# A change to a kernel

A Trainium2 kernel in Tile. Each change is traced through the code before it is run; then its result is given, and at the end why.

## The inputs

From the reference program:

~~~python
kernel_name = 'mk_gps_d2_gnn_r16_b4cb25'
~~~

The reference program's inputs, by name, type and shape:

~~~text
x: float32 [6250, 256]
src: int32 [106250]
dst: int32 [106250]
L0_gnn_W: float32 [256, 8, 32]
L0_gnn_att_src: float32 [8, 32]
L0_gnn_att_dst: float32 [8, 32]
L0_gnn_bias: float32 [256]
L0_mix_Wqkv: float32 [768, 256]
L0_mix_ln1_g: float32 [256]
L0_mix_ln1_b: float32 [256]
L0_mix_W1: float32 [256, 256]
L0_mix_b1: float32 [256]
L0_mix_W2: float32 [256, 256]
L0_mix_b2: float32 [256]
L0_mix_ln2_g: float32 [256]
L0_mix_ln2_b: float32 [256]
L0_ffn_router_w: float32 [8, 256]
L0_ffn_w1: float32 [8, 256, 256]
L0_ffn_b1: float32 [8, 256]
L0_ffn_w2: float32 [8, 256, 256]
L0_ffn_b2: float32 [8, 256]
L1_gnn_W1: float32 [4, 64, 256]
L1_gnn_a1: float32 [4, 128]
L1_gnn_W2: float32 [256, 256]
L1_gnn_a2: float32 [512]
L1_mix_W_qkv: float32 [256, 768]
L1_mix_b_qkv: float32 [768]
L1_mix_W_out: float32 [256, 256]
L1_mix_b_out: float32 [256]
L1_ffn_W1: float32 [256, 1024]
L1_ffn_b1: float32 [1024]
L1_ffn_Wg: float32 [1024, 8]
L1_ffn_bg: float32 [8]
L1_ffn_Wd: float32 [8, 1024, 256]
L1_ffn_bd: float32 [8, 256]
~~~

## The kernel

This version passes the check below. Parts that the changes do not touch are left out, as marked.

~~~python
import math
from contextlib import ExitStack
import concourse.bass as bass
import concourse.tile as tile
from concourse import mybir
from concourse._compat import with_exitstack
from concourse.masks import make_identity
F32 = mybir.dt.float32
F32R = mybir.dt.float32r
BF = mybir.dt.bfloat16
I32 = mybir.dt.int32
AF = mybir.ActivationFunctionType
ALU = mybir.AluOpType
AX = mybir.AxisListType
PSUM = bass.MemoryType.PSUM
DRAM = bass.MemoryType.DRAM
P = 128
N = 6250
D = 256
E = 106250
NB = 49
NP = NB * P
BL = N - (NB - 1) * P
NT = 18
NPC = 3
NH = NT // NPC
CAP = NT * P
# ... lines 28 to 40 stand in the diff
def ap_of(ap, offset, dims):
# ... lines 42 to 67 stand in the diff
def gps_kernel(ctx, tc, I, out, dbg=None):
    nc = tc.nc
    V, S_, G, TE, SP = nc.vector, nc.scalar, nc.gpsimd, nc.tensor, nc.sync
    dram = ctx.enter_context(tc.tile_pool(name="dram", bufs=1, space=DRAM))
    const = ctx.enter_context(tc.tile_pool(name="const", bufs=1))
    ps = ctx.enter_context(tc.tile_pool(name="ps", bufs=1, space=PSUM))
    def bank(tag):
        return ps.tile([P, 512], F32, tag=tag, bufs={"agg": 2, "at": 2, "sm": 1, "mm": 3}[tag], name=tag)
    ident = const.tile([P, P], F32, name="ident")
    make_identity(nc, ident)
    iota_row = const.tile([P, P], F32, name="iota_row")
    iota_col = const.tile([P, 1], F32, name="iota_col")
    ones = const.tile([P, P], F32, name="ones")
    V.memset(ones[:], 1.0)
# ... lines 82 to 87 stand in the diff
    rel = const.tile([P, NB, NT], BF, name="rel")
    iota_bf = const.tile([P, P], BF, name="iota_bf")
    rfm = const.tile([P, NB, NT], BF, name="rfm")
    rbm = const.tile([P, NB, NT], BF, name="rbm")
    fm = const.tile([P, NB, NT], BF, name="fm")
    lm = const.tile([P, NB, NT], BF, name="lm")
    adp0 = const.tile([P, NB, 24], BF, name="adp0")
    adp1 = const.tile([P, NB, 12], BF, name="adp1")
    adp2 = const.tile([P, NB, 3], BF, name="adp2")
    mv0 = const.tile([P, NB, 2], F32, name="mv0")
    rs0 = const.tile([P, NB], F32, name="rs0")
    nm0 = const.tile([P, NB], F32, name="nm0")
    relT = dram.tile([NB, NT, P], BF, name="relT")
    rmask = dram.tile([2, NB, P], F32, name="rmask")
    dcopy = dram.tile([P, EC], I32, name="dcopy")
    table0 = dram.tile([2 * NP, TW], F32, name="table0")
    table1 = dram.tile([2 * NP, TW], F32, name="table1")
# ... lines 105 to 126 stand in the diff
    def mm3(o, ah, al, bh, bl, start, stop):
        TE.matmul(o, ah, bh, start=start, stop=False)
        TE.matmul(o, ah, bl, start=False, stop=False)
        TE.matmul(o, al, bh, start=False, stop=stop)
    def stats(mv, x, n):
        st = sp.tile([P, CM, 6], F32, tag="bnst", bufs=2, name="bnst")
        for j in range(n):
            V.bn_stats(out=st[:, j, :], in_=x[:, j, :])
            V.bn_aggr(out=mv[:, j, :], in_=st[:, j, :])
    def rstd_of(r, nm, mv):
        S_.activation(r, mv[:, :, 1], AF.Sqrt, bias=eps5[:])
        V.reciprocal(r, r)
        V.scalar_tensor_tensor(nm, mv[:, :, 0], -1.0, r, op0=ALU.mult, op1=ALU.mult)
    def normed(o, x, r, nm, n):
        for j in range(n):
            S_.activation(o[:, j, :], x[:, j, :], AF.Identity, bias=nm[:, j:j + 1], scale=r[:, j:j + 1])
    def layernorm(o, x, n):
        mv = sp.tile([P, CM, 2], F32, tag="mv", bufs=2, name="mv")
# ... lines 145 to 148 left out
    def bcast_row(pool, name, src, width, q=None):
# ... lines 150 to 156 left out
    def kd(ap):
        return ap.rearrange("(k p) n -> p k n", p=P)
    def load_kd(pool, name, src, n, tag=None):
        t = pool.tile([P, 2, n], F32, tag=tag or name, name=name)
        SP.dma_start(t[:], kd(src))
        return t
    def split_w(pool, name, t, n):
        hi = pool.tile([P, 2, n], F32R, tag=name + "h", bufs=1, name=name + "h")
        lo = pool.tile([P, 2, n], F32R, tag=name + "l", bufs=1, name=name + "l")
# ... lines 166 to 172 left out
    def transp(pool, name, xt, n, bufs=1, w=None):
        w = w or (CW if n > 1 else P)
        hi = pool.tile([P, 2, w], F32R, tag=name + "h", bufs=bufs, name=name + "h")
        lo = pool.tile([P, 2, w], F32R, tag=name + "l", bufs=bufs, name=name + "l")
        for k in range(2):
            pt_ = bank("mm")
            for j in range(n):
                TE.transpose(pt_[:, j * P:(j + 1) * P], xt[:, j, k * P:(k + 1) * P], ident[:])
            split(hi[:, k, :n * P], lo[:, k, :n * P], pt_[:, :n * P])
        return hi, lo
    def rows_of(ap, b0, n):
        return ap[b0 * P:(b0 + n) * P, :].rearrange("(j p) f -> p j f", p=P)
    def load_nodes(t, src, b0, n):
        if b0 + n == NB and src is I["x"]:
            V.memset(t[:, n - 1, :], 0.0)
            SP.dma_start(t[:BL, n - 1, :], src[(NB - 1) * P:N, :])
            n -= 1
        if n:
# ... lines 191 to 197 stand in the diff
        l = t_("lg")
        m = t_("lm1", 1)
        V.tensor_reduce(out=m, in_=pl, axis=AX.X, op=ALU.max)
        V.tensor_tensor(out=l, in0=pl, in1=m.to_broadcast(sh), op=ALU.subtract)
        S_.activation(l, l, AF.Exp)
        s = t_("ls", 1)
        V.tensor_reduce(out=s, in_=l, axis=AX.X, op=ALU.add)
# ... lines 205 to 233 stand in the diff
        G.iota(ir[:], pattern=[[1, P]], base=0, channel_multiplier=0)
        V.tensor_copy(iota_row[:], ir[:])
        V.tensor_copy(iota_bf[:], ir[:])
# ... lines 237 to 242 stand in the diff
        SP.dma_start(dcopy[:], ap_of(dst_p, 1, [[EC, P], [1, EC]]))
        d0f = pp.tile([P, 1], F32, name="d0f")
        V.tensor_copy(d0f[:], d0[:])
        thr = pp.tile([P, P], F32, name="thr")
        V.tensor_scalar(thr[:], iota_row[:], float(P), None, op0=ALU.mult)
# ... lines 248 to 256 left out
        G.indirect_dma_start(out=drow[:], out_offset=None, in_=dcopy[:],
                             in_offset=bass.IndirectOffsetOnAxis(ap=qi[:, 0:1], axis=0))
# ... lines 259 to 263 left out
        V.tensor_reduce(out=cnt[:], in_=drf[:], axis=AX.X, op=ALU.add)
        ptr = pp.tile([P, 1], F32, name="ptr")
        V.scalar_tensor_tensor(ptr[:], q[:], float(EC), cnt[:], op0=ALU.mult, op1=ALU.add)
        pt_ = bank("sm")
# ... lines 268 to 286 left out
        end = pp.tile([P, NB], F32, name="end")
# ... lines 288 to 322 left out
    GB = 7
# ... lines 324 to 328 left out
        node = pp.tile([P, GB], F32, tag="node", bufs=2, name="node")
# ... lines 330 to 332 left out
        V.tensor_tensor(out=srcx[:, bs, :], in0=srcr[:, bs, :], in1=kp.to_broadcast([P, GB, NT]), op=ALU.mult)
        x_ = pp.tile([P, GB], F32, tag="x_", bufs=2, name="x_")
        V.scalar_tensor_tensor(x_[:], ov[:], float(NP), on[:], op0=ALU.mult, op1=ALU.add)
        V.tensor_tensor(out=srcx[:, bs, 0], in0=srcx[:, bs, 0], in1=x_[:], op=ALU.add)
        df = pp.tile([P, GB, NT + 2], F32, tag="df", bufs=1, name="df")
        V.tensor_tensor(out=df[:], in0=dsth[:, bs, :], in1=kp.to_broadcast([P, GB, NT + 2]), op=ALU.mult)
        V.tensor_tensor(out=df[:], in0=df[:], in1=ov[:, :, None].to_broadcast([P, GB, NT + 2]), op=ALU.subtract)
# ... lines 340 to 343 left out
        cur = df[:, :, 1:NT + 1]
# ... lines 345 to 399 left out
        V.tensor_reduce(out=ad, in_=pad[:, :NT * 3 * H].rearrange("p (t k h) -> p h t k", t=NT, k=3),
                        axis=AX.X, op=ALU.add)
# ... lines 402 to 404 left out
        sh = [P, H, NT]
# ... lines 406 to 410 left out
        V.scalar_tensor_tensor(e, e, slope, e, op0=ALU.mult, op1=ALU.max)
# ... lines 412 to 425 left out
        V.tensor_tensor_scan(f2, rf2, e2, NEG, op0=ALU.add, op1=ALU.max)
# ... lines 427 to 438 left out
        V.tensor_tensor(out=f, in0=f, in1=bk, op=ALU.max)
        V.tensor_tensor(out=bk, in0=fm[:, b:b + 1, :].to_broadcast(sh),
                        in1=pb[:, 0:H, None].to_broadcast(sh), op=ALU.add)
        V.tensor_tensor(out=f, in0=f, in1=bk, op=ALU.max)
        V.tensor_tensor(out=bk, in0=lm[:, b:b + 1, :].to_broadcast(sh),
                        in1=pb[:, H:2 * H, None].to_broadcast(sh), op=ALU.add)
        V.tensor_tensor(out=f, in0=f, in1=bk, op=ALU.max)
# ... lines 446 to 457 left out
        hs = slice(h * NH, (h + 1) * NH)
        s = gp.tile([P, NH, P], F32, tag="s", bufs=3, name="s")
        V.tensor_tensor(out=s[:], in0=iota_bf[:, None, :].to_broadcast([P, NH, P]),
                        in1=rel[:, b, hs, None].to_broadcast([P, NH, P]), op=ALU.is_equal)
# ... lines 462 to 471 left out
    def put_ad(adp, b, pst, c0, H):
        t = sp.tile([P, 8], F32, tag="adr", bufs=2, name="adr")[:, :H]
        V.tensor_copy(adp[:, b, 0:H], pst[:, c0:c0 + H])
        V.tensor_sub(t, pst[:, c0:c0 + H], adp[:, b, 0:H])
        V.tensor_copy(adp[:, b, H:2 * H], t)
        V.tensor_sub(t, t, adp[:, b, H:2 * H])
        V.tensor_copy(adp[:, b, 2 * H:3 * H], t)
    def overfull(table, adp, H, slope, den):
        with tc.tile_pool(name="ov", bufs=1) as op:
            def t_(tag, w, dt=F32):
                return op.tile([P, w], dt, tag=tag, name=tag)
# ... lines 483 to 556 left out
    def attention(table, adp, H, slope, done, filler, budget):
        rows = {b: gat_gather(table, b) for b in range(AHEAD)}
        pes = {0: gat_exp(0, H, slope, rows[0], gat_pre(adp, 0, H))}
        for b in range(NB):
            part = budget(b) / (NPC + 1)
            if b + AHEAD < NB:
                rows[b + AHEAD] = gat_gather(table, b + AHEAD)
            filler.run(part)
            if b + 1 < NB:
                pes[b + 1] = gat_exp(b + 1, H, slope, rows[b + 1], gat_pre(adp, b + 1, H))
            pa = bank("agg")
            pe = pes.pop(b)
            r = rows.pop(b)
            for h in range(NPC):
                gat_piece(b, h, H, r[h], pe, pa)
                filler.run(part)
            done(b, pa)
    fl = Filler()
# ... lines 575 to 582 left out
    wt = pro.tile([P, 2, 272], F32, tag="wld", bufs=1, name="wt")
# ... lines 584 to 591 left out
        wt = pro.tile([P, 2, 272], F32, tag="wld", bufs=1, name="wkv")
# ... lines 593 to 603 left out
    for ci in range(NC):
        b0, n = chunks[ci]
        normed(xs[:, b0:b0 + n], xs[:, b0:b0 + n], rs0[:, b0:b0 + n], nm0[:, b0:b0 + n], n)
        xh, xl = transp(pro, "pxt", xs[:, b0:b0 + n], n, 2)
# ... lines 608 to 614 left out
            ht = pro.tile([P, 264], F32, tag="ht", bufs=2, name="ht")
# ... lines 616 to 643 left out
    with tc.tile_pool(name="w0", bufs=1, reuse_waits="tile") as wp, \
            tc.tile_pool(name="g0", bufs=1, reuse_waits="tile") as gp:
        tw_cm = tc.tile_pool(name="tw0", bufs=2, reuse_waits="tile")
        tw = tw_cm.__enter__()
        qh, ql = split_w(wp, "q", load_kd(tw, "wq", I["L0_mix_WqT"], D, "wld")[:], D)
        m1h, m1l = split_w(wp, "m1", load_kd(tw, "wm1", I["L0_mix_W1T"], D, "wld")[:], D)
        m2 = load_kd(wp, "wm2", I["L0_mix_W2T"], D)
# ... lines 651 to 653 left out
        be1 = bcast_row(wp, "be1", I["L0_mix_ln1_b"], D)
        g2 = bcast_row(wp, "g2", I["L0_mix_ln2_g"], D)
# ... lines 656 to 672 stand in the diff
        fold(tw, wt[:, :, 260:264], wt, bcast_row(tw, "att_d", I["L1_gnn_a1d"], D), 4)
        z1h, z1l = split_w(wp, "z1", wt[:, :, :264], 264)
        tw_cm.__exit__(None, None, None)
        dp_cm = tc.tile_pool(name="d0", bufs=1, reuse_waits="tile")
        dp = dp_cm.__enter__()
        accs = {}
        def mix0(ci):
            b0, n = chunks[ci]
            nt = n * P
            x = dp.tile([P, CM, D], F32, tag="cx", bufs=3, name="cx")
            accs[ci] = x
            load_nodes(x, I["x"], b0, n)
            xn = dp.tile([P, CM, D], F32, tag="cxn", name="cxn")
# ... lines 686 to 694 left out
                ex = dp.tile([P, CW], F32, tag="he", bufs=2, name="exq")
# ... lines 696 to 728 left out
            for j in range(n):
                py = bank("mm")
                for k in range(2):
                    TE.matmul(py[:, :D], hm[:, k, j * P:(j + 1) * P], m2[:, k, :], start=(k == 0), stop=(k == 1))
                V.tensor_add(u[:, j, :], u[:, j, :], py[:, :D])
                yield .9
            layernorm(u, u, n)
            V.tensor_mul(u[:, :n], u[:, :n], bc(g2, n))
            V.tensor_add(u[:, :n], u[:, :n], bc(be2, n))
# ... lines 738 to 744 stand in the diff
            V.tensor_scalar(rd[:], pa[:, D:D + 8], 1e-16, None, op0=ALU.add)
            V.reciprocal(rd[:], rd[:])
            t = dp.tile([P, D], F32, tag="gt", bufs=2, name="gt")
            V.tensor_tensor(out=t[:].rearrange("p (h d) -> p h d", h=8),
                            in0=pa[:, :D].rearrange("p (h d) -> p h d", h=8),
                            in1=rd[:, :, None].to_broadcast([P, 8, 32]), op=ALU.mult)
# ... lines 751 to 829 stand in the diff
    with tc.tile_pool(name="w1", bufs=1, reuse_waits="tile") as wp, \
            tc.tile_pool(name="g1", bufs=1, reuse_waits="tile") as gp:
        tw_cm = tc.tile_pool(name="tw1", bufs=2, reuse_waits="tile")
        tw = tw_cm.__enter__()
        wt = tw.tile([P, 2, 272], F32, tag="wld", bufs=1, name="wt2")
        SP.dma_start(wt[:, :, :D], kd(I["L1_gnn_W2T"]))
# ... lines 836 to 853 left out
        V.tensor_reduce(out=mb[:, 0:1], in_=bk[:], axis=AX.X, op=ALU.add)
# ... lines 855 to 857 left out
        V.tensor_reduce(out=mb[:, 1:2], in_=bq_r[:], axis=AX.X, op=ALU.add)
# ... lines 859 to 877 left out
        po = bank("mm")
# ... lines 879 to 883 left out
        dp = dp_cm.__enter__()
# ... lines 885 to 890 left out
            x = dp.tile([P, CM, D], F32, tag="cx", bufs=2, name="cx1")
            SP.dma_start(x[:, :n], rows_of(xmid, b0, n))
            xn = dp.tile([P, CM, D], F32, tag="cxn", bufs=1, name="cxn1")
# ... lines 894 to 1020 left out
        for ci in range(NC):
            fl.add(mix1(ci))
        attention(table1, adp1, 4, 0.01, gat1_done, fl, lambda b: 9.0)
        fl.drain()
# ... lines 1025 to 1027 left out
    with tc.tile_pool(name="w2", bufs=1, reuse_waits="tile") as wp, \
            tc.tile_pool(name="g2", bufs=1, reuse_waits="tile") as gp:
        dp_cm = tc.tile_pool(name="d2", bufs=1, reuse_waits="tile")
        dp = dp_cm.__enter__()
        f1h = wp.tile([P, 2, 1024], F32R, name="f1h")
        f1l = wp.tile([P, 2, 1024], F32R, name="f1l")
        for q_ in range(4):
            t = dp.tile([P, 2, D], F32, tag="hf", name="fwl")
            SP.dma_start(t[:], kd(I["L1_ffn_W1"])[:, :, q_ * D:(q_ + 1) * D])
            split(f1h[:, :, q_ * D:(q_ + 1) * D], f1l[:, :, q_ * D:(q_ + 1) * D], t[:])
        fb1 = col_vec(wp, "fb1", I["L1_ffn_b1"], 8)
# ... lines 1039 to 1070 stand in the diff
            acc = accs[ci]
            rd = sp.tile([P, 8], F32, tag="rd", bufs=2, name="rd2")
            V.tensor_scalar(rd[:, :1], pa[:, 257:258], 1e-30, None, op0=ALU.max)
# ... lines 1074 to 1081 stand in the diff
            for m in range(8):
                ph_ = bank("mm")
                ms = slice(m * P, (m + 1) * P)
                for k in range(2):
                    mm3(ph_[:, :nt], f1h[:, k, ms], f1l[:, k, ms], xh[:, k, :nt], xl[:, k, :nt], k == 0, k == 1)
                S_.activation(h[:, m, :nt], ph_[:, :nt], AF.Gelu, bias=fb1[:, m:m + 1])
                yield .33 * nt / P
        def gate(ci):
# ... lines 1090 to 1217 stand in the diff
                    yield 3.6 if i < n - 1 else -3.6
# ... lines 1219 to 1232 stand in the diff
        dp_cm.__exit__(None, None, None)
def layout(a):
# ... lines 1235 to 1241 left out
    src, dst = a["src"], a["dst"]
# ... lines 1243 to 1271 left out
~~~

## The check

Each version is built for the chip and then run in the instruction-level simulator with its race detector on. The run must end, and the outputs must be finite and agree with the reference within bounds. A version can fail by a data race, a semaphore race, a deadlock, NaN or inf, wrong values, a read of memory that it has not written, or a refusal by the build. The simulator fills memory that was never written with NaN and refuses most reads of bytes that still belong to an earlier tile. Tile gives a tile its slot at its first write; tiles of one tag take their slots in the order in which the code first writes them, while other ready work may be reordered; a deadlock over slots is found when the kernel is built.

## Change 1, to the kernel above

~~~diff
--- before.py
+++ after.py
@@ -28,13 +28,12 @@
 TW = 264
 MT = 7 * P
 EC = 831
-CH = [3] * 15 + [2] * 2
+CM = 2
+CW = CM * P
+SC0 = [16, 14, 10, 6, 3]
 SC = [20, 16, 13]
-SCM = max(SC)
-CM = max(CH)
-CW = CM * P
-FM = 2
-FW = FM * P
+SCM = max(SC0 + SC)
+TM = max(2 * max(SC0), max(SC)) + 7
 NEG = -1e30
 PAD_DST = 1 << 20
 AHEAD = 2
@@ -42,26 +41,27 @@
     return bass.AP(tensor=ap.tensor, offset=ap.offset + offset, ap=[list(d) for d in dims])
 class Filler:
     def __init__(self):
-        self.q = []
-        self.first = []
-        self.free = True
-    def add(self, gen):
-        self.q.append(gen)
-    def add_first(self, gen):
-        self.first.append(gen)
+        self.first, self.rest, self.cur = [], [], None
+    def add(self, gen, first=False):
+        (self.first if first else self.rest).append(gen)
     def run(self, budget):
-        while budget > 0 and (self.q or self.first):
-            if self.first and self.free:
-                for cost in self.first.pop(0):
-                    budget -= abs(cost)
+        while budget > 0:
+            if self.cur is None:
+                for q in (self.first, self.rest):
+                    if q:
+                        self.cur = q.pop(0)
+                        break
+                else:
+                    return
+            try:
+                cost = next(self.cur)
+            except StopIteration:
+                self.cur = None
                 continue
-            try:
-                cost = next(self.q[0])
-                self.free = cost < 0
-                budget -= abs(cost)
-            except StopIteration:
-                self.q.pop(0)
-                self.free = True
+            budget -= abs(cost)
+            if cost < 0:
+                self.rest.insert(0, self.cur)
+                self.cur = None
     def drain(self):
         self.run(1e30)
 @with_exitstack
@@ -82,6 +82,14 @@
     eps5 = const.tile([P, 1], F32, name="eps5")
     V.memset(eps5[:], 1e-5)
     tie = const.tile([P, 8], F32, name="tie")
+    tri = const.tile([P, P], BF, name="tri")
+    onesb = const.tile([P, P], BF, name="onesb")
+    V.memset(onesb[:], 1.0)
+    ntile = const.tile([P, TM], F32, name="ntile")
+    nsh = const.tile([P, 8, SCM], F32, name="nsh")
+    V.memset(nsh[:], 1.0)
+    V.memset(nsh[:, :, 0:1], 0.0)
+    pw = const.tile([P, NB, 2], F32, name="pw")
     srcx = const.tile([P, NB, NT], I32, name="srcx")
     nov = const.tile([P, 1], I32, name="nov")
     keep = const.tile([P, NB], F32, name="keep")
@@ -105,22 +113,21 @@
     meta = dram.tile([MT, 4], I32, name="meta")
     xmid = dram.tile([NP, D], F32, name="xmid")
     xmix = dram.tile([NP, D], F32, name="xmix")
+    xn0 = [dram.tile([n * P, D], F32, name=f"xn0_{i}") for i, n in enumerate(SC0)]
+    yb0 = [dram.tile([(2 * n + 7) * P, D], F32, name=f"yb0_{i}") for i, n in enumerate(SC0)]
+    xr0 = dram.tile([NP, D], F32, name="xr0")
     xn3 = [dram.tile([n * P, D], F32, name=f"xn3_{i}") for i, n in enumerate(SC)]
     xres = dram.tile([NP, D], F32, name="xres")
     ybuf = [dram.tile([(n + 7) * P, D], F32, name=f"ybuf_{i}") for i, n in enumerate(SC)]
     sp = ctx.enter_context(tc.tile_pool(name="sp", bufs=2))
-    chunks = []
-    for n in CH:
-        chunks.append((sum(CH[:len(chunks)]), n))
-    NC = len(CH)
-    sc0 = [sum(SC[:i]) for i in range(len(SC))]
-    chunks2 = []
-    for b0, n in zip(sc0, SC):
-        while n:
-            m = min(FM, n)
-            chunks2.append((b0, m))
-            b0 += m
-            n -= m
+    def cut(sizes):
+        starts = [sum(sizes[:i]) for i in range(len(sizes))]
+        return starts, [(b0 + i, min(CM, n - i)) for b0, n in zip(starts, sizes) for i in range(0, n, CM)]
+    sc00, chunks = cut(SC0)
+    sc0, chunks2 = cut(SC)
+    NC = len(chunks)
+    def at(starts, b):
+        return max(i for i in range(len(starts)) if starts[i] <= b)
     def split(hi, lo, src):
         S_.activation(hi, src, AF.Copy)
         V.tensor_sub(lo, src, hi.bitcast(F32))
@@ -191,7 +198,7 @@
             SP.dma_start(t[:, :n], rows_of(src, b0, n))
     def bc(v, n):
         return v[:, None, :].to_broadcast([P, n, D])
-    def top(c, pl, n, ntop):
+    def top(pl, n, masks, ws):
         sh = [P, n, 8]
         def t_(tag, w=8):
             return sp.tile([P, CM, w], F32, tag=tag, bufs=2, name=tag)[:, :n, :]
@@ -205,29 +212,105 @@
         V.reciprocal(s, s)
         V.tensor_tensor(out=l, in0=l, in1=s.to_broadcast(sh), op=ALU.mult)
         tb = tie[:, None, :].to_broadcast(sh)
-        tot = None
-        for i in range(ntop):
-            V.tensor_reduce(out=m, in_=l, axis=AX.X, op=ALU.max)
+        for i, (mk, w) in enumerate(zip(masks, ws)):
+            V.tensor_reduce(out=w, in_=l, axis=AX.X, op=ALU.max)
             k = t_("lk")
-            V.tensor_tensor(out=k, in0=l, in1=m.to_broadcast(sh), op=ALU.is_equal)
+            V.tensor_tensor(out=k, in0=l, in1=w.to_broadcast(sh), op=ALU.is_equal)
             V.tensor_tensor(out=k, in0=k, in1=tb, op=ALU.mult)
             f = t_("lf", 1)
             V.tensor_reduce(out=f, in_=k, axis=AX.X, op=ALU.max)
-            V.tensor_tensor(out=k, in0=k, in1=f.to_broadcast(sh), op=ALU.is_equal)
-            if i == 0:
-                V.tensor_tensor(out=c, in0=k, in1=m.to_broadcast(sh), op=ALU.mult)
-                if ntop > 1:
-                    tot = t_("ltot", 1)
-                    V.tensor_copy(tot, m)
-                    V.scalar_tensor_tensor(l, k, -2.0, l, op0=ALU.mult, op1=ALU.add)
-            else:
-                V.tensor_add(tot, tot, m)
-                V.tensor_tensor(out=k, in0=k, in1=m.to_broadcast(sh), op=ALU.mult)
-                V.tensor_add(c, c, k)
-        if ntop > 1:
-            V.tensor_scalar(tot, tot, 1e-12, None, op0=ALU.max)
-            V.reciprocal(tot, tot)
-            V.tensor_tensor(out=c, in0=c, in1=tot.to_broadcast(sh), op=ALU.mult)
+            V.tensor_tensor(out=mk, in0=k, in1=f.to_broadcast(sh), op=ALU.is_equal)
+            if i + 1 < len(masks):
+                V.scalar_tensor_tensor(l, mk, -2.0, l, op0=ALU.mult, op1=ALU.add)
+    def route(dp, masks, nb, stride):
+        K = len(masks)
+        T = K * nb + 7
+        def t_(tag, shape, dt=F32, bufs=1):
+            return dp.tile(shape, dt, tag="r" + tag, bufs=bufs, name="r" + tag)
+        mk = masks[0][:, :nb, :]
+        if K > 1:
+            mk = t_("mk", [P, SCM, 8], BF)[:, :nb, :]
+            V.tensor_add(mk, masks[0][:, :nb, :], masks[1][:, :nb, :])
+        mf = mk.rearrange("p b e -> p (b e)")
+        pw_ = bank("sm")
+        pt_ = pw_[:, 256:]
+        TE.matmul(pw_[:, :nb * 8], tri[:], mf, start=True, stop=True)
+        TE.matmul(pt_[:, :nb * 8], onesb[:], mf, start=True, stop=True)
+        tot = t_("tot", [P, 8, SCM])
+        V.tensor_copy(tot[:, :, :nb], pt_[:, :nb * 8].rearrange("p (b e) -> p e b", e=8))
+        if nb < SCM:
+            V.memset(tot[:, :, nb:], 0.0)
+        inc = t_("inc", [P, 8, SCM])
+        V.tensor_tensor_scan(inc[:].rearrange("p e b -> p (e b)"), nsh[:].rearrange("p e b -> p (e b)"),
+                             tot[:].rearrange("p e b -> p (e b)"), 0.0, op0=ALU.mult, op1=ALU.add)
+        cti = t_("cti", [P, 8], I32)
+        V.tensor_scalar(cti[:], inc[:, :, SCM - 1], 127.0, None, op0=ALU.add)
+        V.tensor_scalar(cti[:], cti[:], 7, None, op0=ALU.arith_shift_right)
+        ct = t_("ct", [P, 8])
+        V.tensor_copy(ct[:], cti[:])
+        end = t_("end", [P, 8])
+        V.tensor_tensor_scan(end[:], ones[:, :8], ct[:], 0.0, op0=ALU.mult, op1=ALU.add)
+        st = t_("st", [P, 8])
+        V.tensor_sub(st[:], end[:], ct[:])
+        V.tensor_scalar(st[:], st[:], float(P), None, op0=ALU.mult)
+        V.tensor_sub(inc[:], inc[:], tot[:])
+        V.tensor_tensor(out=inc[:], in0=inc[:], in1=st[:, :, None].to_broadcast([P, 8, SCM]), op=ALU.add)
+        V.tensor_tensor(out=inc[:, :, :nb], in0=inc[:, :, :nb],
+                        in1=pw_[:, :nb * 8].rearrange("p (b e) -> p e b", e=8), op=ALU.add)
+        slot = t_("slot", [P, K, SCM])
+        for i in range(K):
+            V.tensor_tensor(out=tot[:, :, :nb], in0=inc[:, :, :nb],
+                            in1=masks[i][:, :nb, :].rearrange("p b e -> p e b"), op=ALU.mult)
+            V.tensor_reduce(out=slot[:, i, :nb], in_=tot[:, :, :nb].rearrange("p e b -> p b e"), axis=AX.X, op=ALU.add)
+        sli = t_("sli", [P, K, SCM], I32, 2)
+        V.tensor_copy(sli[:, :, :nb], slot[:, :, :nb])
+        ki = t_("ki", [P, K, SCM], I32)
+        V.tensor_scalar(ki[:, :, :nb], sli[:, :, :nb], 7, None, op0=ALU.arith_shift_right)
+        kf = t_("kf", [P, K, SCM])
+        V.tensor_copy(kf[:, :, :nb], ki[:, :, :nb])
+        V.scalar_tensor_tensor(slot[:, :, :nb], kf[:, :, :nb], -float(P), slot[:, :, :nb], op0=ALU.mult, op1=ALU.add)
+        te = t_("te", [P, TM, 7], BF)
+        V.tensor_tensor(out=te[:, :T], in0=ntile[:, :T, None].to_broadcast([P, T, 7]),
+                        in1=end[:, None, :7].to_broadcast([P, T, 7]), op=ALU.is_ge)
+        tf = t_("tf", [P, TM])
+        V.tensor_reduce(out=tf[:, :T], in_=te[:, :T], axis=AX.X, op=ALU.add)
+        ti = t_("ti", [P, TM], I32, 2)
+        V.tensor_scalar(ti[:, :T], tf[:, :T], float(stride), None, op0=ALU.mult)
+        sel = t_("sel", [8, TM], F32R, 2)
+        V.tensor_scalar(sel[:, :T], tf[:8, :T], iota_col[:8, 0:1], None, op0=ALU.is_equal)
+        yield 3.0
+        pp_ = bank("sm")
+        for j in range(nb):
+            for i in range(K):
+                oh = t_("oh", [P, P], BF, 2)
+                V.tensor_scalar(oh[:], iota_bf[:], slot[:, i, j:j + 1], None, op0=ALU.is_equal)
+                kt = t_("kt", [P, 2 * TM], BF, 2)
+                V.tensor_scalar(kt[:, :T], ntile[:, :T], kf[:, i, j:j + 1], iota_col[:, 0:1],
+                                op0=ALU.is_equal, op1=ALU.mult)
+                V.tensor_scalar(kt[:, T:2 * T], ntile[:, :T], kf[:, i, j:j + 1], float(j),
+                                op0=ALU.is_equal, op1=ALU.mult)
+                TE.matmul(pp_[:, :2 * T], oh[:], kt[:, :2 * T],
+                          start=(j == 0 and i == 0), stop=(j == nb - 1 and i == K - 1))
+            yield .3
+        nf = t_("nf", [P, TM])
+        V.tensor_copy(nf[:, :T], pp_[:, :T])
+        node = t_("node", [P, TM], I32, 2)
+        V.scalar_tensor_tensor(node[:, :T], pp_[:, T:2 * T], float(P), nf[:, :T], op0=ALU.mult, op1=ALU.add)
+        yield 1.0
+        return T, sli, node, ti, sel
+    def split8(pool, tw, name, src):
+        t = tw.tile([8, D], F32, tag="b8", name="b8")
+        SP.dma_start(t[:], src)
+        hi = pool.tile([8, D], F32R, name=name + "h")
+        lo = pool.tile([8, D], F32R, name=name + "l")
+        split(hi[:], lo[:], t[:])
+        return hi, lo
+    def add_bias(o, sel, g, b):
+        s_ = sel[:, g:g + 1].to_broadcast([8, P])
+        TE.matmul(o, s_, b[0][:], start=False, stop=False)
+        TE.matmul(o, s_, b[1][:], start=False, stop=True)
+    def gathered(o, src, ix):
+        G.indirect_dma_start(out=o, out_offset=None, in_=src, in_offset=bass.IndirectOffsetOnAxis(ap=ix, axis=0))
     src_p, dst_p = I["src"], I["dst"]
     def edge_ranges(pp):
         ir = pp.tile([P, P], I32, name="ir")
@@ -237,6 +320,8 @@
         ic = pp.tile([P, 1], I32, name="ic")
         G.iota(ic[:], pattern=[[0, 1]], base=0, channel_multiplier=1)
         V.tensor_copy(iota_col[:], ic[:])
+        V.tensor_copy(ntile[:], iota_row[:, :TM])
+        V.tensor_scalar(tri[:], iota_row[:], iota_col[:, 0:1], None, op0=ALU.is_gt)
         V.tensor_scalar(tie[:], iota_row[:, :8], -1.0, 8.0, op0=ALU.mult, op1=ALU.add)
         d0 = pp.tile([P, 1], I32, name="d0")
         SP.dma_start(d0[:], ap_of(dst_p, 1, [[EC, P], [1, 1]]))
@@ -656,17 +741,15 @@
         be2 = bcast_row(wp, "be2", I["L0_mix_ln2_b"], D)
         gb = bcast_row(wp, "gb", I["L0_gnn_bias"], D)
         rt = load_kd(wp, "rt", I["L0_ffn_rT"], 8)
-        w1h = wp.tile([P, 8, 2, D], F32R, name="w1h")
-        w1l = wp.tile([P, 8, 2, D], F32R, name="w1l")
+        w1e = wp.tile([P, 8, 2, D], F32, name="w1e")
         w2e = wp.tile([P, 8, 2, D], F32, name="w2e")
         for e in range(8):
-            t = load_kd(tw, "wexp", I["L0_ffn_w1"][e], D, "wld")
-            split(w1h[:, e], w1l[:, e], t[:])
+            SP.dma_start(w1e[:, e], kd(I["L0_ffn_w1"][e]))
             SP.dma_start(w2e[:, e], kd(I["L0_ffn_w2"][e]))
-        b1e = wp.tile([P, 8, 2], F32, name="b1e")
-        SP.dma_start(b1e[:], I["L0_ffn_b1"].rearrange("e (k p) -> p e k", p=P))
-        b2e = wp.tile([8, D], F32, name="b2e")
-        SP.dma_start(b2e[:], I["L0_ffn_b2"])
+        w1f = w1e[:].rearrange("p e k n -> p (e k n)")
+        w2f = w2e[:].rearrange("p e k n -> p (e k n)")
+        b1e = split8(wp, tw, "b1e", I["L0_ffn_b1"])
+        b2e = split8(wp, tw, "b2e", I["L0_ffn_b2"])
         wt = tw.tile([P, 2, 272], F32, tag="wld1", bufs=1, name="wt1")
         SP.dma_start(wt[:, :, :D], kd(I["L1_gnn_W1T"]))
         fold(tw, wt[:, :, 256:260], wt, bcast_row(tw, "att_s", I["L1_gnn_a1s"], D), 4)
@@ -738,7 +821,7 @@
             V.tensor_add(x[:, :n], x[:, :n], u[:, :n])
             yield 0.1
         def gat0_done(b, pa):
-            ci = next(i for i in range(NC) if chunks[i][0] <= b < chunks[i][0] + chunks[i][1])
+            ci = at([c[0] for c in chunks], b)
             acc = accs[ci]
             j = b - chunks[ci][0]
             rd = sp.tile([P, 8], F32, tag="rd", bufs=2, name="rd")
@@ -751,79 +834,121 @@
             V.tensor_add(t[:], t[:], gb[:])
             V.scalar_tensor_tensor(acc[:, j, :], t[:], 0.0, acc[:, j, :], op0=ALU.max, op1=ALU.add)
             if j == chunks[ci][1] - 1:
-                fl.add(moe(ci))
+                fl.add(gate0(ci), True)
                 if ci + 2 < NC:
-                    fl.add(mix0(ci + 2))
-        def moe(ci):
+                    fl.add(mix0(ci + 2), True)
+                s = at(sc00, b)
+                if b == sc00[s] + SC0[s] - 1:
+                    fl.add(experts0(s))
+        masks = {}
+        def gate0(ci):
             acc = accs.pop(ci)
             b0, n = chunks[ci]
             nt = n * P
+            s = at(sc00, b0)
+            c0 = b0 - sc00[s]
             xn = dp.tile([P, CM, D], F32, tag="cxn", name="cxn2")
             layernorm(xn, acc, n)
+            SP.dma_start(rows_of(xn0[s], c0, n), xn[:, :n])
             V.tensor_add(acc[:, :n], acc[:, :n], xn[:, :n])
-            xh, xl = transp(dp, "xt", xn, n)
+            SP.dma_start(rows_of(xr0, b0, n), acc[:, :n])
+            xT = dp.tile([P, 2, CW], F32, tag="u", name="xTg")
+            for k in range(2):
+                pt_ = bank("mm")
+                for j in range(n):
+                    TE.transpose(pt_[:, j * P:(j + 1) * P], xn[:, j, k * P:(k + 1) * P], ident[:])
+                S_.activation(xT[:, k, :nt], pt_[:, :nt], AF.Copy)
             yield .25 * n
             pl = bank("sm")
             for j in range(n):
-                i = 0
                 for k in range(2):
-                    for xx in (xh, xl):
-                        TE.matmul(pl[:, j * 8:(j + 1) * 8], xx[:, k, j * P:(j + 1) * P].bitcast(F32), rt[:, k, :],
-                                  start=(i == 0), stop=(i == 3))
-                        i += 1
-            cmb = sp.tile([P, CM, 8], F32, tag="cmb", bufs=2, name="cmb")
-            top(cmb[:, :n], pl[:, :n * 8].rearrange("p (j e) -> p j e", e=8), n, 2)
-            yield .9 * n
-            pcT = bank("sm")
-            for j in range(n):
-                TE.transpose(pcT[:8, j * P:(j + 1) * P], cmb[:, j, :], ident[:])
-            cT = sp.tile([8, CW], F32, tag="cT", bufs=1, name="cT")
-            S_.activation(cT[:, :nt], pcT[:8, :nt], AF.Copy)
-            for j in range(n):
-                pb_ = bank("mm")
-                TE.matmul(pb_[:, :D], cT[:, j * P:(j + 1) * P], b2e[:], start=True, stop=True)
-                V.tensor_add(acc[:, j, :], acc[:, j, :], pb_[:, :D])
-                yield .5
-            for e in range(8):
-                h = dp.tile([P, 2, CW], F32, tag="he", bufs=2, name="he")
-                for m in range(2):
-                    ph_ = bank("mm")
+                    TE.matmul(pl[:, j * 8:(j + 1) * 8], xT[:, k, j * P:(j + 1) * P], rt[:, k, :],
+                              start=(k == 0), stop=(k == 1))
+            if c0 == 0:
+                masks[s] = [dp.tile([P, SCM, 8], BF, tag=f"mk{i}", bufs=2, name=f"mk{i}") for i in range(2)]
+            ws = [pw[:, b0:b0 + n, i:i + 1] for i in range(2)]
+            top(pl[:, :n * 8].rearrange("p (j e) -> p j e", e=8), n, [m[:, c0:c0 + n, :] for m in masks[s]], ws)
+            tot = sp.tile([P, CM, 1], F32, tag="ltot", bufs=2, name="ltot")
+            V.tensor_add(tot[:, :n], ws[0], ws[1])
+            V.tensor_scalar(tot[:, :n], tot[:, :n], 1e-12, None, op0=ALU.max)
+            V.reciprocal(tot[:, :n], tot[:, :n])
+            V.tensor_tensor(out=pw[:, b0:b0 + n, :], in0=pw[:, b0:b0 + n, :], in1=tot[:, :n].to_broadcast([P, n, 2]),
+                            op=ALU.mult)
+            yield 1.0 * n
+        def experts0(s):
+            nb, bb = SC0[s], sc00[s]
+            T, sli, node, ti, sel = yield from route(dp, masks.pop(s), nb, 2 * D)
+            xg, hs = {}, {}
+            def fetch(g):
+                xg[g] = dp.tile([P, D], F32, tag="xg", bufs=3, name="xg")
+                gathered(xg[g][:], xn0[s][:], node[:, g:g + 1])
+            def turned(t, tag):
+                pt_ = bank("mm")
+                for k in range(2):
+                    TE.transpose(pt_[:, k * P:(k + 1) * P], t[:, k * P:(k + 1) * P], ident[:])
+                o = dp.tile([P, 2, P], F32, tag=tag, bufs=2, name=tag)
+                S_.activation(o[:].rearrange("p k n -> p (k n)"), pt_[:, :D], AF.Copy)
+                return o
+            def layer(t, w, r, b, g):
+                po = bank("mm")
+                for k in range(2):
+                    TE.matmul(po[:, :D], t[:, k, :], w[:, bass.ds(r + k * D, D)], start=(k == 0), stop=False)
+                add_bias(po[:, :D], sel, g, b)
+                return po
+            for g in range(2):
+                fetch(g)
+            yield 3.0
+            for g in range(T + 1):
+                if g + 2 < T:
+                    fetch(g + 2)
+                if g < T:
+                    xT = turned(xg.pop(g), "xT")
+                    r = TE.value_load(ti[0:1, g:g + 1], min_val=0, max_val=7 * 2 * D)
+                    ph = layer(xT, w1f, r, b1e, g)
+                    h = dp.tile([P, D], F32, tag="eh", bufs=2, name="eh")
+                    S_.activation(h[:], ph[:, :D], AF.Gelu)
+                    hs[g] = h, r
+                if g:
+                    h, r = hs.pop(g - 1)
+                    py = layer(turned(h, "hT"), w2f, r, b2e, g - 1)
+                    y = dp.tile([P, D], F32, tag="ey", bufs=2, name="ey")
+                    S_.activation(y[:], py[:, :D], AF.Copy)
+                    SP.dma_start(yb0[s][(g - 1) * P:g * P, :], y[:])
+                yield -2.6
+            for b0, n in chunks:
+                if not bb <= b0 < bb + nb:
+                    continue
+                acc = dp.tile([P, CM, D], F32, tag="cr", bufs=2, name="cr")
+                SP.dma_start(acc[:, :n], rows_of(xr0, b0, n))
+                for j in range(n):
+                    for i in range(2):
+                        yg = dp.tile([P, D], F32, tag="yg", bufs=3, name="yg")
+                        gathered(yg[:], yb0[s][:], sli[:, i, b0 + j - bb:b0 + j - bb + 1])
+                        V.scalar_tensor_tensor(acc[:, j, :], yg[:], pw[:, b0 + j, i:i + 1], acc[:, j, :],
+                                               op0=ALU.mult, op1=ALU.add)
+                SP.dma_start(rows_of(xmid, b0, n), acc[:, :n])
+                mv = mv0[:, b0:b0 + n, :]
+                stats(mv, acc, n)
+                rstd_of(rs0[:, b0:b0 + n], nm0[:, b0:b0 + n], mv)
+                xn = dp.tile([P, CM, D], F32, tag="cxn", name="cxn3")
+                normed(xn, acc, rs0[:, b0:b0 + n], nm0[:, b0:b0 + n], n)
+                yield .5 * n
+                xh, xl = transp(dp, "xt", xn, n)
+                yield .25 * n
+                for j in range(n):
+                    ph = bank("mm")
                     for k in range(2):
-                        ms = slice(m * P, (m + 1) * P)
-                        mm3(ph_[:, :nt], w1h[:, e, k, ms], w1l[:, e, k, ms], xh[:, k, :nt], xl[:, k, :nt],
-                            k == 0, k == 1)
-                    S_.activation(h[:, m, :nt], ph_[:, :nt], AF.Gelu, bias=b1e[:, e, m:m + 1])
-                    yield .33 * n
-                for j in range(n):
-                    py = bank("mm")
-                    for k in range(2):
-                        TE.matmul(py[:, :D], h[:, k, j * P:(j + 1) * P], w2e[:, e, k, :],
-                                  start=(k == 0), stop=(k == 1))
-                    V.scalar_tensor_tensor(acc[:, j, :], py[:, :D], cmb[:, j, e:e + 1], acc[:, j, :],
-                                           op0=ALU.mult, op1=ALU.add)
-                    yield .9
-            SP.dma_start(rows_of(xmid, b0, n), acc[:, :n])
-            mv = mv0[:, b0:b0 + n, :]
-            stats(mv, acc, n)
-            rstd_of(rs0[:, b0:b0 + n], nm0[:, b0:b0 + n], mv)
-            xn = dp.tile([P, CM, D], F32, tag="cxn", name="cxn3")
-            normed(xn, acc, rs0[:, b0:b0 + n], nm0[:, b0:b0 + n], n)
-            xh, xl = transp(dp, "xt", xn, n)
-            yield .25 * n
-            for j in range(n):
-                ph = bank("mm")
-                for k in range(2):
-                    js = slice(j * P, (j + 1) * P)
-                    mm3(ph[:, :264], xh[:, k, js], xl[:, k, js], z1h[:, k, :], z1l[:, k, :], k == 0, k == 1)
-                ht = dp.tile([P, TW], F32, tag="ht", bufs=2, name="ht1")
-                S_.activation(ht[:], ph[:, :TW], AF.Copy)
-                put_ad(adp1, b0 + j, ph, 260, 4)
-                SP.dma_start(table1[(b0 + j) * P:(b0 + j + 1) * P, :], ht[:])
-                yield .7
+                        js = slice(j * P, (j + 1) * P)
+                        mm3(ph[:, :264], xh[:, k, js], xl[:, k, js], z1h[:, k, :], z1l[:, k, :], k == 0, k == 1)
+                    ht = dp.tile([P, TW], F32, tag="ht", bufs=2, name="ht1")
+                    S_.activation(ht[:], ph[:, :TW], AF.Copy)
+                    put_ad(adp1, b0 + j, ph, 260, 4)
+                    SP.dma_start(table1[(b0 + j) * P:(b0 + j + 1) * P, :], ht[:])
+                    yield .7 if j < n - 1 else -.7
         fl.add(mix0(0))
         fl.add(mix0(1))
         fl.drain()
-        attention(table0, adp0, 8, 0.2, gat0_done, fl, lambda b: 20.0)
+        attention(table0, adp0, 8, 0.2, gat0_done, fl, lambda b: 14.0)
         fl.drain()
         dp_cm.__exit__(None, None, None)
     overfull(table1, adp1, 4, 0.01, den1)
@@ -1039,32 +1164,19 @@
         wg = wp.tile([P, 8, 8], F32, name="wg")
         SP.dma_start(wg[:], kd(I["L1_ffn_Wg"]))
         bg = bcast_row(wp, "bg", I["L1_ffn_bg"], 8)
-        bd = wp.tile([8, D], F32, name="bd")
-        SP.dma_start(bd[:], I["L1_ffn_bd"])
+        bd = split8(wp, dp, "bd", I["L1_ffn_bd"])
         wd = wp.tile([P, 8, 8, D], F32, name="wd")
         for e in range(8):
             SP.dma_start(wd[:, e], kd(I["L1_ffn_Wd"][e]))
         wdf = wd[:].rearrange("p e k n -> p (e k n)")
-        tri = wp.tile([P, P], BF, name="tri")
-        V.tensor_scalar(tri[:], iota_row[:], iota_col[:, 0:1], None, op0=ALU.is_gt)
-        onesb = wp.tile([P, P], BF, name="onesb")
-        V.memset(onesb[:], 1.0)
-        ntile = wp.tile([P, 32], F32, name="ntile")
-        V.tensor_copy(ntile[:], iota_row[:, :32])
-        nsh = wp.tile([P, 8, SCM], F32, name="nsh")
-        V.memset(nsh[:], 1.0)
-        V.memset(nsh[:, :, 0:1], 0.0)
-        pw = wp.tile([P, NB], F32, name="pw")
         accs = {}
         masks = {}
         def acc2(ci):
             b0, n = chunks2[ci]
-            accs[ci] = dp.tile([P, FM, D], F32, tag="cx", bufs=3, name="cx2")
+            accs[ci] = dp.tile([P, CM, D], F32, tag="cx", bufs=3, name="cx2")
             SP.dma_start(accs[ci][:, :n], rows_of(xmix, b0, n))
-        def sc_of(b):
-            return next(i for i in range(len(SC)) if sc0[i] <= b < sc0[i] + SC[i])
         def gat2_done(b, pa):
-            ci = next(i for i in range(len(chunks2)) if chunks2[i][0] <= b < chunks2[i][0] + chunks2[i][1])
+            ci = at([c[0] for c in chunks2], b)
             j = b - chunks2[ci][0]
             if j == 0 and ci + 1 < len(chunks2):
                 acc2(ci + 1)
@@ -1074,8 +1186,8 @@
             V.reciprocal(rd[:, :1], rd[:, :1])
             V.scalar_tensor_tensor(acc[:, j, :], pa[:, :D], rd[:, 0:1], acc[:, j, :], op0=ALU.mult, op1=ALU.add)
             if j == chunks2[ci][1] - 1:
-                fl.add_first(gate(ci))
-                s = sc_of(b)
+                fl.add(gate(ci), True)
+                s = at(sc0, b)
                 if b == sc0[s] + SC[s] - 1:
                     fl.add(experts(s))
         def hidden(h, xh, xl, nt):
@@ -1090,128 +1202,53 @@
             acc = accs.pop(ci)
             b0, n = chunks2[ci]
             nt = n * P
-            xn = dp.tile([P, FM, D], F32, tag="cxn", bufs=1, name="cxnf")
+            xn = dp.tile([P, CM, D], F32, tag="cxn", bufs=1, name="cxnf")
             layernorm(xn, acc, n)
-            s = sc_of(b0)
-            SP.dma_start(rows_of(xn3[s], b0 - sc0[s], n), xn[:, :n])
-            xh, xl = transp(dp, "xt", xn, n, 1, FW)
+            s = at(sc0, b0)
+            c0 = b0 - sc0[s]
+            SP.dma_start(rows_of(xn3[s], c0, n), xn[:, :n])
+            SP.dma_start(rows_of(xres, b0, n), acc[:, :n])
+            xh, xl = transp(dp, "xt", xn, n)
             yield .25 * n
-            h = dp.tile([P, 8, FW], F32, tag="hf", name="hf")
+            h = dp.tile([P, 8, CW], F32, tag="hf", name="hf")
             yield from hidden(h, xh, xl, nt)
             pl = bank("sm")
             for j in range(n):
                 for k in range(8):
                     TE.matmul(pl[:, j * 8:(j + 1) * 8], h[:, k, j * P:(j + 1) * P], wg[:, k, :],
                               start=(k == 0), stop=(k == 7))
-            lg = sp.tile([P, FM, 8], F32, tag="lgt", bufs=2, name="lgt")
+            lg = sp.tile([P, CM, 8], F32, tag="lgt", bufs=2, name="lgt")
             V.tensor_tensor(out=lg[:, :n], in0=pl[:, :n * 8].rearrange("p (j e) -> p j e", e=8),
                             in1=bg[:, None, :].to_broadcast([P, n, 8]), op=ALU.add)
-            cmb = sp.tile([P, FM, 8], F32, tag="cmb", bufs=2, name="cmbf")
-            top(cmb[:, :n], lg[:, :n], n, 1)
-            V.tensor_reduce(out=pw[:, b0:b0 + n], in_=cmb[:, :n], axis=AX.X, op=ALU.add)
-            s = sc_of(b0)
-            if b0 == sc0[s]:
+            if c0 == 0:
                 masks[s] = dp.tile([P, SCM, 8], BF, tag="mk", bufs=2, name="mk")
-            V.tensor_scalar(masks[s][:, b0 - sc0[s]:b0 - sc0[s] + n, :], cmb[:, :n], 0.0, None, op0=ALU.is_gt)
-            pcT = bank("sm")
-            for j in range(n):
-                TE.transpose(pcT[:8, j * P:(j + 1) * P], cmb[:, j, :], ident[:])
-            cT = sp.tile([8, FW], F32, tag="cT", bufs=1, name="cTf")
-            S_.activation(cT[:, :nt], pcT[:8, :nt], AF.Copy)
+            top(lg[:, :n], n, [masks[s][:, c0:c0 + n, :]], [pw[:, b0:b0 + n, 0:1]])
             yield 2.0 * n
-            for j in range(n):
-                pb_ = bank("mm")
-                TE.matmul(pb_[:, :D], cT[:, j * P:(j + 1) * P], bd[:], start=True, stop=True)
-                V.tensor_add(acc[:, j, :], acc[:, j, :], pb_[:, :D])
-            SP.dma_start(rows_of(xres, b0, n), acc[:, :n])
-            yield .5 * n
         def experts(s):
             nb, bb = SC[s], sc0[s]
-            T = nb + 7
-            mk = masks.pop(s)
-            mf = mk[:, :nb, :].rearrange("p b e -> p (b e)")
-            pw_ = bank("sm")
-            pt_ = pw_[:, 256:]
-            TE.matmul(pw_[:, :nb * 8], tri[:], mf, start=True, stop=True)
-            TE.matmul(pt_[:, :nb * 8], onesb[:], mf, start=True, stop=True)
-            def t_(tag, shape, dt=F32, bufs=1):
-                return dp.tile(shape, dt, tag=tag, bufs=bufs, name=tag)
-            tot = t_("rt_tot", [P, 8, SCM])
-            V.tensor_copy(tot[:, :, :nb], pt_[:, :nb * 8].rearrange("p (b e) -> p e b", e=8))
-            if nb < SCM:
-                V.memset(tot[:, :, nb:], 0.0)
-            inc = t_("rt_inc", [P, 8, SCM])
-            V.tensor_tensor_scan(inc[:].rearrange("p e b -> p (e b)"), nsh[:].rearrange("p e b -> p (e b)"),
-                                 tot[:].rearrange("p e b -> p (e b)"), 0.0, op0=ALU.mult, op1=ALU.add)
-            cti = t_("rt_cti", [P, 8], I32)
-            V.tensor_scalar(cti[:], inc[:, :, SCM - 1], 127.0, None, op0=ALU.add)
-            V.tensor_scalar(cti[:], cti[:], 7, None, op0=ALU.arith_shift_right)
-            ct = t_("rt_ct", [P, 8])
-            V.tensor_copy(ct[:], cti[:])
-            end = t_("rt_end", [P, 8])
-            V.tensor_tensor_scan(end[:], ones[:, :8], ct[:], 0.0, op0=ALU.mult, op1=ALU.add)
-            st = t_("rt_st", [P, 8])
-            V.tensor_sub(st[:], end[:], ct[:])
-            V.tensor_scalar(st[:], st[:], float(P), None, op0=ALU.mult)
-            V.tensor_sub(inc[:], inc[:], tot[:])
-            V.tensor_tensor(out=inc[:], in0=inc[:], in1=st[:, :, None].to_broadcast([P, 8, SCM]), op=ALU.add)
-            V.tensor_tensor(out=inc[:, :, :nb], in0=inc[:, :, :nb],
-                            in1=pw_[:, :nb * 8].rearrange("p (b e) -> p e b", e=8), op=ALU.add)
-            V.tensor_tensor(out=inc[:, :, :nb], in0=inc[:, :, :nb],
-                            in1=mk[:, :nb, :].rearrange("p b e -> p e b"), op=ALU.mult)
-            slot = t_("rt_slot", [P, SCM])
-            V.tensor_reduce(out=slot[:, :nb], in_=inc[:, :, :nb].rearrange("p e b -> p b e"), axis=AX.X, op=ALU.add)
-            sli = t_("rt_sli", [P, SCM], I32, 2)
-            V.tensor_copy(sli[:, :nb], slot[:, :nb])
-            ki = t_("rt_ki", [P, SCM], I32)
-            V.tensor_scalar(ki[:, :nb], sli[:, :nb], 7, None, op0=ALU.arith_shift_right)
-            kf = t_("rt_kf", [P, SCM])
-            V.tensor_copy(kf[:, :nb], ki[:, :nb])
-            pf = t_("rt_pf", [P, SCM])
-            V.scalar_tensor_tensor(pf[:, :nb], kf[:, :nb], -float(P), slot[:, :nb], op0=ALU.mult, op1=ALU.add)
-            te = t_("rt_te", [P, 32, 7])
-            V.tensor_tensor(out=te[:, :T], in0=ntile[:, :T, None].to_broadcast([P, T, 7]),
-                            in1=end[:, None, :7].to_broadcast([P, T, 7]), op=ALU.is_ge)
-            tf = t_("rt_tf", [P, 32])
-            V.tensor_reduce(out=tf[:, :T], in_=te[:, :T], axis=AX.X, op=ALU.add)
-            ti = t_("rt_ti", [P, 32], I32, 2)
-            V.tensor_scalar(ti[:, :T], tf[:, :T], float(8 * D), None, op0=ALU.mult)
-            yield 3.0
-            pp_ = bank("sm")
-            for j in range(nb):
-                oh = t_("rt_oh", [P, P], F32, 2)
-                V.tensor_scalar(oh[:], iota_row[:], pf[:, j:j + 1], None, op0=ALU.is_equal)
-                nid = t_("rt_nid", [P, 1], F32, 2)
-                V.tensor_scalar(nid[:], iota_col[:], float(j * P), None, op0=ALU.add)
-                kt = t_("rt_kt", [P, 32], F32, 2)
-                V.tensor_scalar(kt[:, :T], ntile[:, :T], kf[:, j:j + 1], nid[:, 0:1], op0=ALU.is_equal, op1=ALU.mult)
-                TE.matmul(pp_[:, :T], oh[:], kt[:, :T], start=(j == 0), stop=(j == nb - 1))
-                yield .3
-            node = t_("rt_node", [P, 32], I32, 2)
-            V.tensor_copy(node[:, :T], pp_[:, :T])
+            T, sli, node, ti, sel = yield from route(dp, [masks.pop(s)], nb, 8 * D)
             xgs = {}
             def fetch(g):
-                n = min(FM, T - g)
-                xgs[g] = dp.tile([P, FM, D], F32, tag="xg", bufs=2, name="xg")
-                for i in range(n):
-                    G.indirect_dma_start(out=xgs[g][:, i, :], out_offset=None, in_=xn3[s][:],
-                                         in_offset=bass.IndirectOffsetOnAxis(ap=node[:, g + i:g + i + 1], axis=0))
+                xgs[g] = dp.tile([P, CM, D], F32, tag="xg", bufs=2, name="xg")
+                for i in range(min(CM, T - g)):
+                    gathered(xgs[g][:, i, :], xn3[s][:], node[:, g + i:g + i + 1])
             fetch(0)
             yield 3.
-            for g in range(0, T, FM):
-                if g + FM < T:
-                    fetch(g + FM)
-                n = min(FM, T - g)
-                xh, xl = transp(dp, "xt", xgs.pop(g), n, 1, FW)
+            for g in range(0, T, CM):
+                if g + CM < T:
+                    fetch(g + CM)
+                n = min(CM, T - g)
+                xh, xl = transp(dp, "xt", xgs.pop(g), n)
                 yield .25 * n
-                h = dp.tile([P, 8, FW], F32, tag="hf", name="hx")
+                h = dp.tile([P, 8, CW], F32, tag="hf", name="hx")
                 yield from hidden(h, xh, xl, n * P)
                 for i in range(n):
                     r = TE.value_load(ti[0:1, g + i:g + i + 1], min_val=0, max_val=7 * 8 * D)
                     py = bank("mm")
                     for k in range(8):
                         TE.matmul(py[:, :D], h[:, k, i * P:(i + 1) * P], wdf[:, bass.ds(r + k * D, D)],
-                                  start=(k == 0), stop=(k == 7))
+                                  start=(k == 0), stop=False)
+                    add_bias(py[:, :D], sel, g + i, bd)
                     yt = dp.tile([P, D], F32, tag="yt", bufs=2, name="yt")
                     S_.activation(yt[:], py[:, :D], AF.Copy)
                     SP.dma_start(ybuf[s][(g + i) * P:(g + i + 1) * P, :], yt[:])
@@ -1219,14 +1256,13 @@
             for j in range(nb):
                 b = bb + j
                 yg = dp.tile([P, D], F32, tag="yg", bufs=2, name="yg")
-                G.indirect_dma_start(out=yg[:], out_offset=None, in_=ybuf[s][:],
-                                     in_offset=bass.IndirectOffsetOnAxis(ap=sli[:, j:j + 1], axis=0))
+                gathered(yg[:], ybuf[s][:], sli[:, 0, j:j + 1])
                 xr = dp.tile([P, D], F32, tag="xr", bufs=2, name="xr")
                 SP.dma_start(xr[:], xres[b * P:(b + 1) * P, :])
-                V.scalar_tensor_tensor(xr[:], yg[:], pw[:, b:b + 1], xr[:], op0=ALU.mult, op1=ALU.add)
+                V.scalar_tensor_tensor(xr[:], yg[:], pw[:, b, 0:1], xr[:], op0=ALU.mult, op1=ALU.add)
                 r = BL if b == NB - 1 else P
                 SP.dma_start(out["out"][b * P:b * P + r, :], xr[:r])
-                yield .5
+                yield -.5
         acc2(0)
         attention(table0, adp2, 1, 0.01, gat2_done, fl, lambda b: 18.0)
         fl.drain()
~~~

### Trace

1. Hunks in order.
 - Constants: `CH`, `FM`, `FW` go; `CM = 2`, `CW = 256`, `SC0 = [16, 14, 10, 6, 3]`, `SCM = 20`, `TM = max(32, 20) + 7 = 39`.
 - `Filler`: queues `first`, `rest` and a current generator.
 - Const pool: `tri`, `onesb`, `ntile`, `nsh`, `pw`.
 - DRAM: `xn0`, `yb0`, `xr0`; `cut` builds chunk lists.
 - `top` writes masks and weights; new `route`, `split8`, `add_bias`, `gathered`.
 - `edge_ranges` fills `ntile` and `tri`.
 - Layer-0 weights: `w1e`, `w2e` in F32, split biases.
 - `moe` becomes `gate0` plus `experts0`; budget 20 to 14.
 - Layer 2 uses `route`, `split8`, `add_bias`.

2. Chunks. The `SC0` sizes sum to 49. `cut` gives 8+7+5+3+2 = 25 chunks, all of 2 blocks except the last, (48, 1). `load_nodes` on that one clears `t[:, 0, :]`, loads BL rows, makes n = 0 and `if n:` skips the rest. `transp` with n = 1 picks w = P under tags also used at 256; a tag's slot has the size of its largest tile, and the slices stop at `n * P`. The shown uses close.

3. Names and tags. Does `hi = pool.tile([8, D], F32R, name=name + "h")`, called for `b1e` and `b2e` in a one-buffer pool, share one slot? No tag is given. The `xn3` and `ybuf` list comprehensions also give a `name` and no tag, in a version that builds, so the name likely serves as the tag. The two biases have different names and therefore separate slots.

4. First writers. `ntile` is copied from `iota_row[:, :TM]` and `tri` is made just after `iota_col` is filled; 39 columns fit in 128. `onesb` and `nsh` are memset at the start. `pw` columns are written by `top` for each chunk before the normalisation reads them. `xn0[s]` and `xr0` rows are written by each `gate0`. All tiles g = 0..T-1 of `yb0[s]` are written, since the loop runs to T and stores g-1. Nothing is read unwritten here.

5. `top`. For i = 0 the maximum goes to `w`, the tie-broken one-hot goes to `mk`, and `l` loses 2 at that expert; for i = 1 the next expert is found. The weights are then divided by the clamped total, as the removed lines did. For one mask `pw[..., 0:1]` is the maximum, which is what the old reduce of `cmb` gave. Equal arithmetic.

6. `route`, s = 0: nb = 16, K = 2, T = 39. `mf` has 128 columns; `pt_` begins at column 256, and for layer 2 nb = 20 gives 160, so the halves are disjoint. Both matmuls use `start=True` in one bank: the second clears the written bits of the first. The Trainium skill's PSUM page says that only bits are cleared, not data, and neither group has a later accumulating matmul. Closed.

7. Slots. `tri[p, q]` is q > p, so `pw_` is an exclusive prefix. `nsh` resets the scan at b = 0 of each expert. `inc - tot + st + prefix` is the slot; two masks name different experts, so the slots differ. Eight ceilings over 2·16·128 assignments need at most 32 + 7 = 39 tiles, which is T. Padding tiles count 7 ends and take expert 7.

8. Node indices. Are they exact in BF? `kt[:, :T]` carries p up to 127 and `kt[:, T:2T]` carries j up to 19, both exact in bf16; `oh` is 0 or 1. The accumulation has one `start` at (0, 0) and one `stop` at the end; 2T = 78 columns. `node = 128·j + p` is formed in fp32 with one PSUM operand and one SBUF operand. Empty slots yield node 0, a written row. The largest slot is 39·128 - 1, inside `yb0[0]`.

9. Expert weights. `ti` is expert·512; the largest start is 3584, plus 256 for k = 1, plus 256 columns = 4096 = 8·2·256. The old code used w1 with the input dimension on partitions as lhsT; now it is the rhs and `xT` the lhsT, giving tokens × outputs. Biases lie along the free dimension, so a one-hot `sel` column against `[8, D]` adds row e. `sel` is written directly as F32R by VectorE, and the bias halves by `split`. Stationary `to_broadcast([8, P])` is a zero step in a later dimension with partitions in dim 0, which the SBUF page's encoding allows; no printed rule refuses it. The group runs F32 then F32R into fp32 PSUM, with `stop` on the last.

10. Lifetimes in `experts0`. At iteration g, `xg` g, g+1 and g+2 are live: 3 slots. `eh` g and g-1 are live: 2 slots. Each `xT` and `hT` is consumed at once. `mm` is needed one at a time with three slots. `r` of g-1 is read after `r` of g is loaded, so two values live. At `yield -2.6` what is held is `xg`, `eh` and routing tiles, which `gate0` and `mix0` in their printed lines do not use. In the tail the negative yield comes after the last `xt`, `ht` and `cr` use. Shared `cxn`, `xt` and `sm` are not held over a negative yield.

11. Filler order. `gate0` goes to `first`, so whenever `cur` is None every pending gate precedes the next `experts0`; a `route(s)` therefore sees all its masks. `rest.insert(0, cur)` keeps the experts in order. A `mix0(ci + 2)` queued at the end of chunk ci has three blocks of budget 14, that is 42, before its `acc` is first read. Ahead of it stand a gate of 2.5 and at most about 12 of a non-yielding route stretch. The cost of `mix0` is partly left out, but the old expert cost near 15 of 20 per block suggests room.

12. Mask slots, the main suspicion. `mk0` and `mk1` have two buffers, so s = 4 needs s = 2 released. Experts cost about 139 for s = 0 and 125 for s = 1. With roughly 8 of 14 per block left, s = 0 ends near block 32 and s = 1 near 47, and the s = 4 gate comes after block 47: close. If that gate is traced before `route(2)`, its mask write waits on later readers. Those readers need no slot the gate keeps: `pl` is released once the softmax has read it, and `lk`, `lg` are not used by `route`. Since other ready work may be reordered, `route(2)` can go first. A cycle does not follow from the printed lines, though the margin is thin.

13. Space. Layer 0 loses 16384 bytes of `w1l`, and about 13 KiB more through CM 3 to 2, `he` and `cT`. It gains about 18 KiB of expert tiles, 6.5 KiB of routing and masks, 3 KiB of biases and 1.7 KiB of constants. The totals nearly cancel; the full total cannot be formed because many tiles are left out.

14. Layer 2. T = 27, 23, 20; stride 8·D matches `wdf`. `bd` now enters y and is weighted by `pw`, where it was weighted by `cmb` before: same sum. `sli[:, 0, j:j + 1]` and `pw[:, b, 0:1]` match the new shapes. `xres` is stored before the gate and read later through a tracked DRAM tile.

15. Forecast. No certain fault emerges. The riskiest new access is the s = 4 mask write into the slot of s = 2, closed by `route` reading its masks before its first `yield 3.0` without needing the gate's slots; after that, the space balance. The change is forecast to pass.

Verdict before the run: it passes the check (chance of passing: 73 in 100).

### Result

The version passed the check.

## Why change 1 passed

A near version read memory that it had not written, or went out of bounds:

~~~text
RuntimeError: Attempt to read data for sbuf tensor rkt_13606 (id: 1948) accessed memory that's potentially conflicting with
  - rkt_8170 (line 229, id: 1183)
~~~

From that version to this one:

~~~diff
--- before.py
+++ after.py
@@ -285,10 +285,10 @@
                 oh = t_("oh", [P, P], BF, 2)
                 V.tensor_scalar(oh[:], iota_bf[:], slot[:, i, j:j + 1], None, op0=ALU.is_equal)
-                kt = t_("kt", [P, 2, TM], BF, 2)
-                V.tensor_scalar(kt[:, 0, :T], ntile[:, :T], kf[:, i, j:j + 1], iota_col[:, 0:1],
+                kt = t_("kt", [P, 2 * TM], BF, 2)
+                V.tensor_scalar(kt[:, :T], ntile[:, :T], kf[:, i, j:j + 1], iota_col[:, 0:1],
                                 op0=ALU.is_equal, op1=ALU.mult)
-                V.tensor_scalar(kt[:, 1, :T], ntile[:, :T], kf[:, i, j:j + 1], float(j),
+                V.tensor_scalar(kt[:, T:2 * T], ntile[:, :T], kf[:, i, j:j + 1], float(j),
                                 op0=ALU.is_equal, op1=ALU.mult)
-                TE.matmul(pp_[:, :2 * TM], oh[:], kt[:].rearrange("p a t -> p (a t)"),
+                TE.matmul(pp_[:, :2 * T], oh[:], kt[:, :2 * T],
                           start=(j == 0 and i == 0), stop=(j == nb - 1 and i == K - 1))
             yield .3
@@ -296,5 +296,5 @@
         V.tensor_copy(nf[:, :T], pp_[:, :T])
         node = t_("node", [P, TM], I32, 2)
-        V.scalar_tensor_tensor(node[:, :T], pp_[:, TM:TM + T], float(P), nf[:, :T], op0=ALU.mult, op1=ALU.add)
+        V.scalar_tensor_tensor(node[:, :T], pp_[:, T:2 * T], float(P), nf[:, :T], op0=ALU.mult, op1=ALU.add)
         yield 1.0
         return T, sli, node, ti, sel
~~~

The easiest place to break was the operand `kt` in `route`. `TM` is 39, but `T = K * nb + 7` is 39 only for the first layer-0 group; the next are 35, 27, 19 and 13, and layer 2 has 27, 23 and 20.

The near version wrote `kt[:, 0, :T]` and `kt[:, 1, :T]`, yet its matmul read all `2 * TM` columns. With T = 35, columns 35 to 38 of each half are never written in the new tile and still carry bytes of the `rkt` tile that held the slot. The message names exactly this: a read of `rkt_13606` conflicting with `rkt_8170`. That the pair comes from the group with T = 35 is likely; the message does not give T.

This version packs the halves as `kt[:, :T]` and `kt[:, T:2 * T]` and reads `kt[:, :2 * T]`, so every column read was written. The PSUM side moved with it: `pp_[:, :T]` and `pp_[:, T:2 * T]` are what the matmul fills. The deciding rule, that most reads of an earlier tile's bytes are refused, comes from the check's description and the message.

On a chip (not run), the near version's stale columns would reach only `pp_` columns that nobody reads.

The trace in hindsight. Step 8 came nearest, with "2T = 78 columns", but that holds for the first group only; it never set the columns written beside those read at smaller T.

Step 11: "at most about 12 of a non-yielding route stretch" is low. For 16 blocks, 3.0 + 4.8 + 1.0 + 3.0 + 2.6 = 14.4 up to the first negative yield.



Steps 11 to 13 leaned on left-out lines. The pass settles, for this build, the slot doubt over the s = 4 masks and the space doubt.

To carry over. When tiles sized for the largest case are reused for smaller groups, compare for each smaller size the columns written with the columns the consumer reads, and check that the PSUM offsets follow the same packing.
